# A change to a kernel

A Trainium2 kernel in raw Bass. Each change is traced through the code before it is run; then its result is given, and at the end why.

## The inputs

The reference program's inputs, by name, type and shape:

~~~text
x: float32 [6250, 256]
src: int32 [200000]
dst: int32 [200000]
L0_gnn_W: float32 [256, 256]
L0_gnn_att_src: float32 [4, 64]
L0_gnn_att_dst: float32 [4, 64]
L0_mix_W_qkv: float32 [256, 768]
L0_mix_b_qkv: float32 [768]
L0_mix_W_out: float32 [256, 256]
L0_mix_b_out: float32 [256]
L0_ffn_Wr: float32 [256, 8]
L0_ffn_br: float32 [8]
L0_ffn_W1: float32 [8, 256, 256]
L0_ffn_b1: float32 [8, 256]
L0_ffn_g1: float32 [8, 256]
L0_ffn_be1: float32 [8, 256]
L0_ffn_m1: float32 [8, 256]
L0_ffn_v1: float32 [8, 256]
L0_ffn_W2: float32 [8, 256, 256]
L0_ffn_b2: float32 [8, 256]
L0_ffn_g2: float32 [8, 256]
L0_ffn_be2: float32 [8, 256]
L0_ffn_m2: float32 [8, 256]
L0_ffn_v2: float32 [8, 256]
L0_ffn_Wo: float32 [8, 256, 256]
L0_ffn_bo: float32 [8, 256]
~~~

## The kernel

This version passes the check below. Parts that the changes do not touch are left out, as marked.

~~~python
from contextlib import ExitStack
import numpy as np
import concourse.bass as bass
from concourse import mybir
ALU = mybir.AluOpType
ACT = mybir.ActivationFunctionType
AX = mybir.AxisListType.X
F32 = mybir.dt.float32
BF16 = mybir.dt.bfloat16
I32 = mybir.dt.int32
I16 = mybir.dt.int16
P = 128
N, D = 6250, 256
HEADS, HD = 4, 64
# ... lines 15 to 17 left out
CH = 4
GE = CH * P
NG = -(-EDGES // GE)
NX = NB - 1
SV = 8
# ... lines 23 to 39 left out
E, LN_EPS, BN_EPS, DIV_EPS, NORM_EPS = 8, 1e-5, 1e-3, 1e-7, 1e-12
# ... lines 41 to 44 left out
SLOPE = 0.2
ONE = 1
# ... lines 47 to 95 left out
def prepare(nc, io, dr, K):
    with ExitStack() as ctx:
# ... lines 98 to 132 left out
        ps_l = m.ps("ps_last", [P, 2 * GE], BF16)
# ... lines 134 to 151 left out
        def whole(c):
            return slice(c * IB, (c + 1) * IB)
        def nodes(ap, b, n):
            return ap[b * P:(b + n) * P, :].rearrange("(j p) c -> p j c", p=P)
        with nc.Block() as block:
# ... lines 157 to 204 left out
            def _(pe):
# ... lines 206 to 228 left out
                def turn_lists(t):
# ... lines 230 to 239 left out
                    for j in range(CH):
                        mm = pe.transpose(ps_l[:, j * P:j * P + r], lastf[0:r, j * P:(j + 1) * P], K.cstb[0:r, 0:r])
# ... lines 242 to 294 left out
            def _(act):
# ... lines 296 to 310 left out
                def lists_out(t):
                    r = rows[t]
                    act.wait_ge(last_t, t + 1)
                    act.copy(K.last[:, t * GE:t * GE + r * CH].rearrange("p (v j) -> p j v", j=CH),
                             ps_l[:, 0:GE].rearrange("p (j v) -> p j v", j=CH)[:, :, 0:r]).then_inc(lastc_d, 1)
# ... lines 316 to 331 left out
            def _(dve):
# ... lines 333 to 370 left out
                def less_mean(w, sums, done):
                    dve.scalar_tensor_tensor(w, bc(sums, 1, 2), -1.0 / D, w, ALU.mult, ALU.add).then_inc(done, 1)
# ... lines 373 to 380 left out
                def groups():
                    dve.wait_ge(summed, 1)
                    link(dve.tensor_copy(blkf[:], ps_g[:, 0:NVT]))
                    link(dve.tensor_tensor(grp[:], nv[:], blkf[:], ALU.subtract))
# ... lines 385 to 422 left out
                def spreads(t):
                    r = rows[t]
                    at = slice(t * GE, t * GE + r * CH)
                    dve.wait_ge(rel_t, t + 1)
                    dve.tensor_tensor(K.rel[:, at].rearrange("p (v j) -> p j v", j=CH),
                                      ps_r[:].rearrange("p (j v) -> p j v", j=CH)[:, :, 0:r],
                                      bc(base[:, t * P:t * P + r], 1, CH), ALU.subtract).then_inc(rel_d, 1)
                def centre(i):
# ... lines 431 to 435 left out
                    for kh in range(2):
                        link(dve.tensor_scalar(w[:, kh, :], wqkv[:, kh, i * D:(i + 1) * D],
                                               mean[:, 3 * i + kh:3 * i + kh + 1], None, ALU.subtract))
                    link(dve.tensor_scalar(b[:], bqkv[:, i * D:(i + 1) * D],
                                           mean[:, 3 * i + 2:3 * i + 3], None, ALU.subtract))
# ... lines 441 to 444 left out
                def batch_norms(part):
# ... lines 446 to 452 left out
                    link(dve.tensor_tensor(bnp[:, 0:2, :], bnp[:, 0:2, :], bnp[:, 6:8, :], ALU.subtract))
# ... lines 454 to 526 left out
def attend(nc, io, dr, K):
    with ExitStack() as ctx:
# ... lines 529 to 535 left out
        hot_t = m.sb("hot_t", [P, SV, CH * P], BF16)
# ... lines 537 to 540 left out
        asrc = m.sb("asrc", [P, CH, HEADS, SV])
# ... lines 542 to 545 left out
        pair = m.sb("pair", [P, 3, 2 * HEADS, SV], BF16)
# ... lines 547 to 551 left out
        sc = m.sb("sc", [P, SV * CH * HEADS])
        w = m.sb("w", [P, SV * CH, HEADS])
        ps_t, ps_fml, ps_q, ps_v = (m.ps(n, [P, 512]) for n in ("ps_at", "ps_fml", "ps_q", "ps_v"))
        NM = 3 * HEADS + 1
        FF, FM = CH * HEADS * SV, CH * HEADS * SV + SV * NM
        ps_f, ps_m, ps_l = ps_fml[:, 0:FF], ps_fml[:, FF:FM], ps_fml[:, FM:FM + SV * CH * 2 * HEADS]
        iota = ps_v[:, 0:P]
        w_v = ps_v[:, P:P + SV * CH * HEADS].rearrange("p (c h) -> p c h", h=HEADS)
        fo_v = ps_v[:, P + SV * CH * HEADS:P + SV * CH * HEADS + HEADS * SV]
        xb = m.sb("xb", [P, 2, D])
        kn, kk = m.sb("kn", [P, 2, D]), m.sb("kk", [P, MW])
        xnk = m.sb("xnk", [P, 2, D])
        ats = m.sb("k_xn_sums", [P, 2, D])
        diag = [ats[:, 0, q * P:(q + 1) * P] for q in range(2)]
        std, rstd = K.rs[:, 0, :], K.rs[:, 1, :]
        ks, col, root = m.sb("ks", [P, 4, 2]), m.sb("k_sums", [P, 4]), m.sb("k_root", [P, 4])
        one = m.sb("one", [P, 1])
        small = m.sb("small_a", [P, 6, IB])
        first_in = m.sem("first_nodes_in")
        q2t, q4t, mixed = kn[:, 0, :].rearrange("p (k n) -> p k n", n=P), kn[:, 1, :].rearrange("p (k n) -> p k n", n=P), kk
        xb_in, mix_out, xk_in, xn_in, xr_in = m.sem("xb_in"), K.mix_out, m.sem("xk_in"), m.sem("xn_in"), m.sem("x_rows_in")
        bq_in = m.sem("bq_in")
        ps_o = [m.ps(f"ps_o{i}", [P, 2 * CH * P], BF16) for i in range(2)]
        ps_y = [m.ps(f"ps_y{i}", [P, 512]) for i in range(2)]
        got = [m.sem(f"gathered{q}") for q in range(2)]
        settled, settled_act = K.att["settled_a"], K.att["settled_act"]
        dl_in = m.sem("dlist_in")
        (hot_d, dbig_d, step_d, at_d, fmax_d, ft_d, tail_d, sm_d, loaded, gone_d, sv_d, mx_d, run_d,
         saved, old1, old_d, z_d, lk_d, fa_d, fo_d, ho_d, ht_d, look_d, s1_d, s2_d, s3_d, s4_d, w_d,
         vo_d, qt_d, q2_d, q4_d, mix_d, mixc_d, hotw_d, ya_d, msum_d, tp1_d, tp2_d, tp3_d, pp_d, z1_d, lk1_d,
         y_d, py_d, sc_d, acc_d, as_d, iota_d, wv_d, fov_d,
         k_d, kb_d, k2_d, kr1_d, kr_d, kn_d, ka_d, kas_d, col_d, one_d, root_d, kv_d, kvs_d, lim_d, rec_d, kv1_d,
         fq1_d, fq2_d, froot_d, fq3_d, base_d, dg_d) = (K.att[n] for n in ATTEND_COUNTS)
        YV = CH - 1
        SN, S0, S1, S2 = 1, 1, 1 + HEADS * SV, 1 + 2 * HEADS * SV
        def hv(t, at):
            return t[:, at:at + HEADS * SV].rearrange("p (h v) -> p h v", v=SV)
        def following(q, i, n):
            return 1 - q, i + q, lambda k: n(k) + k
        def steps(body):
            for s in range(NS):
                body(s % 2, s // 2, lambda k, s=s: s * k)
        def pair_at(s):
            return PRE + s if s < FIN else None
        def mixes(s):
            n, double = s - FIN - 1, NB - (NS - FIN - 1)
            if n < 0:
                return ()
            return (2 * n, 2 * n + 1) if n < double else (n + double,)
        def first_mix(s):
            return mixes(s)[0] if len(mixes(s)) == 2 else None
        def last_mix(s):
            return mixes(s)[-1] if mixes(s) else None
        def visits_in(s):
            return min(SV, NG + NX - s * SV)
        def seen(s):
            return s * SV
        def first_bank(p):
            return (ps_y[1], ps_t)[p % 2]
        assert sum(map(visits_in, range(NS))) == NG + NX
        def width(p):
            return min(2, NB - 2 * p)
        assert sum(len(mixes(s)) for s in range(NS)) == NB and mixes(NS - 1)[-1] == NB - 1
        FREE = (NS - 1)
        assert FREE * SV - NX >= NG + 1 - RING // 2
        with nc.Block() as block:
            @block.gpsimd
            def _(pool):
# ... lines 620 to 700 left out
                    plain_in(p + 1)
                steps(body)
                sp.wait_ge(mix_out, 16 + 16 * NB)
                sp.wait_ge(first_in, 16)
            @block.scalar
            def _(act):
                def scaled(q, i, n):
                    act.wait_ge(dl_in, n(16 * HEADS) + 16 * HEADS)
                    act.wait_ge(step_d, ONE + n(2))
                    act.mul(dbig[:], dlist[:], BIG).then_inc(dbig_d, 1)
                def visits(n):
                    words = []
                    for k in range(2):
                        words.append(nc.values_load(K.slot[0:1, bass.ds(n(2) + k, 1)], engines=[act.engine], min_val=0, max_val=(1 << 16) - 1,
                                                    skip_runtime_bounds_check_because="four slots of four bits"))
                        yield
                    need = []
                    for v in (visits_in(n(1)) - 2, visits_in(n(1)) - 1):
                        need.append([act.value_load(K.need[k][0:1, bass.ds(n(SV) + v, 1)], min_val=16 * CH, max_val=16 * CH * NGP) for k in range(2)])
                        yield
                    slot = [nc.s_assert_within(act.snap((words[v // 4] >> (4 * (v % 4))) & (RING - 1)), 0, RING - 1,
                                               skip_runtime_bounds_check_because="four bits") for v in range(SV)]
                    for v in range(SV):
                        act.to_reg(slot[v])
                        if v % 4 == 3:
                            ahead["step"] = slot, need
                            yield
                def turned(p, n):
                    act.wait_ge(ho_d, ONE + n(SV // 2) + (p + 1))
                    act.copy(hot_t[:, 2 * p:2 * p + 2, :].rearrange("p v n -> p (v n)"), ps_o[p % 2][:]).then_inc(ht_d, 1)
# ... lines 731 to 737 stand in the diff
                                act.wait_ge(got[k], need[v > 0][k])
# ... lines 739 to 745 stand in the diff
                    if n(1) == FIN:
                        act.wait_ge(col_d, ONE + KP)
                        act.activation(root[:, 0:2], col[:, 2:4], ACT.Sqrt).then_inc(root_d, 1)
                    if early is not None:
                        fourth(early, (0, 1, 2))
                        diagonal(late)
                    turned(2, n)
                    if keyed is not None:
                        square(keyed)
                    turned(3, n)
                    if keyed is not None:
                        normed(keyed)
                    for v in range(2):
                        widen(v, q, n)
                    if early is not None:
                        mix_copy(early)
                    act.wait_ge(fa_d, ONE + n(1) + 1)
                    act.wait_ge(acc_d, ONE + seen(n(1)))
# ... lines 764 to 775 stand in the diff
                            mul = act.activation(y[v % 2][:, YV, at],
                                                 xg[:, bass.ds(slot[v], 1), YV, at].rearrange("p o c -> p (o c)"), ACT.Copy,
                                                 scale=w[:, v * CH + YV, h:h + 1])
                        mul.then_inc(ya_d, 1)
                        if 1 <= v <= 6 and n(1) < NS - 1:
                            if v == 1:
                                after = visits(following(q, i, n)[2])
                            next(after)
                        if v == visits_in(n(1)) - 1 < 6 and n(1) < NS - 1:
                            for _ in after:
                                pass
                        if late is not None and v < 3:
                            fourth(late, (v,))
                        if v == 3 and FIN <= n(1) < NS - 1:
                            diagonal(mixes(n(1) + 1)[0])
                        if v == 0 and n(1) == NS - 1:
                            act.wait_ge(first_in, 16)
                            act.activation(small[:, 2, :].unsqueeze(2), K.t7[:, :, D + 1:D + 2], ACT.Sqrt).then_inc(froot_d, 1)
                        if late is not None and v == 5:
                            mix_copy(late)
                def square(p):
                    bank = first_bank(p) if p < PRE else ps_q
                    act.wait_ge(kb_d, ONE + p + 1)
                    for k in range(width(p)):
                        at = bank[:, k * D:(k + 1) * D]
                        sq = act.activation(at, at, ACT.Square, accum_out=ks[:, 0, k:k + 1])
                    sq.then_inc(k2_d, 1)
                def normed(p):
                    bank = first_bank(p) if p < PRE else ps_q
                    act.wait_ge(kr_d, ONE + p + 1)
                    act.wait_ge(ka_d, ONE + p)
                    for k in range(width(p)):
                        at = bank[:, k * D:(k + 1) * D]
                        act.activation(kn[:, k, :], at, ACT.Copy, scale=ks[:, 3, k:k + 1])
                        sq = act.activation(kk[:, k * D:(k + 1) * D], at, ACT.Square, scale=ks[:, 2, k:k + 1])
# ... lines 811 to 825 left out
                    if b > 1:
                        act.wait_ge(qt_d, ONE + b - 1)
                    act.activation(diag[b % 2], K.cst[:, C_ID:C_ID + P], ACT.Copy, scale=std[:, b:b + 1]).then_inc(dg_d, 1)
                def mix_copy(b):
                    act.wait_ge(mix_d, ONE + b + 1)
                    act.copy(mixed[:, 0:D + 2], ps_q[:, 0:D + 2]).then_inc(mixc_d, 1)
                def widen(v, q, n):
                    act.wait_ge(hot_d, ONE + n(4) + 4)
                    act.wait_ge(py_d, ONE + seen(n(1)) + max(v - 1, 0))
                    act.copy(hotw[v % 2][:], hot[q][:, v, :, :]).then_inc(hotw_d, 1)
                ahead = {}
                for _ in visits(lambda k: 0):
                    pass
                scaled(0, 0, lambda k: 0)
                square(0)
                for p in range(PRE):
                    normed(p)
                    if p + 1 < PRE:
                        square(p + 1)
                steps(body)
            @block.tensor
            def _(pe):
                ident = K.cst[:, C_ID:C_ID + P]
                def turn(p, q, n):
                    pe.wait_ge(hot_d, ONE + n(4) + 4)
                    pe.wait_ge(ht_d, ONE + n(SV // 2) + max(p - 1, 0))
                    for v in (2 * p, 2 * p + 1):
                        for j in range(CH):
                            at = (v % 2 * CH + j) * P
                            mm = pe.transpose(ps_o[p % 2][:, at:at + P], hot[q][:, v, j, :], K.cstb[:, 0:P])
                    mm.then_inc(ho_d, 1)
                def body(q, i, n):
                    pe.wait_ge(fmax_d, ONE + n(1))
                    pe.wait_ge(as_d, ONE + n(1) + 1)
                    for j in range(CH):
                        pe.transpose(ps_t[0:HEADS * SV, j * P:(j + 1) * P],
                                     asrc[:, j, :, :].rearrange("p h v -> p (h v)"), ident).then_inc(at_d, 1)
                    for p in range(2):
                        turn(p, q, n)
                    keyed, early, late = pair_at(n(1)), first_mix(n(1)), last_mix(n(1))
                    pe.wait_ge(fmax_d, ONE + n(1) + 1)
                    pe.wait_ge(tail_d, ONE + n(2))
                    settle(pe, settled)
                    for j in range(CH):
                        pe.transpose(ps_f[:, j * HEADS * SV:(j + 1) * HEADS * SV], fmax[:, j * P:(j + 1) * P],
                                     ident[0:HEADS * SV, 0:HEADS * SV]).then_inc(ft_d, 1)
                    if keyed is not None:
                        keys(keyed)
                    if n(1) == FIN:
                        values()
                    if early is not None:
                        queries(early)
                        values_of(early)
                    elif late is not None:
                        queries(late)
                    pe.wait_ge(tp3_d, ONE + n(1) + 1)
                    pe.wait_ge(sv_d, ONE + n(1))
                    for v in range(SV):
                        for j in range(CH):
                            mm = pe.matmul(ps_m[:, v * NM:(v + 1) * NM], hot[q][:, v, j, :], tail[:, v, j, :],
                                           start=(j == 0), stop=(j == CH - 1))
                    mm.then_inc(sm_d, 1)
                    for p in range(2, SV // 2):
                        turn(p, q, n)
# ... lines 890 to 896 stand in the diff
                        for j in range(CH):
                            c = v * CH + j
# ... lines 899 to 905 stand in the diff
                    if early is not None:
                        queries(late)
                    if late is not None:
                        values_of(late)
                    for v in range(visits_in(n(1))):
                        pe.wait_ge(hotw_d, ONE + seen(n(1)) + (v + 1))
                        pe.wait_ge(y_d, ONE + seen(n(1)) + (v + 1))
                        pe.wait_ge(acc_d, ONE + seen(n(1)) + max(v - 1, 0))
                        for j in range(CH):
                            if j == YV:
                                pe.wait_ge(ya_d, ONE + seen(n(1)) + (v + 1))
                            mm = pe.matmul(ps_y[v % 2][:, 0:RW], hotw[v % 2][:, j, :], y[v % 2][:, j, :],
                                           start=(j == 0), stop=(j == CH - 1))
                        mm.then_inc(py_d, 1)
                        if late is not None and v == 3:
                            mix(late)
                def keys(p):
                    bank = first_bank(p) if p < PRE else ps_q
                    pe.wait_ge(xk_in, 16 * p + 16)
                    if p < PRE:
                        pe.wait_ge(kn_d, ONE + max(p - 1, 0))
                    else:
                        pe.wait_ge(kas_d, ONE + p)
                    for k in range(width(p)):
                        for kh in range(2):
                            mm = pe.matmul(bank[:, k * D:(k + 1) * D], xb[:, k, kh * P:(kh + 1) * P], K.wk[:, kh, :],
                                           start=(kh == 0), stop=(kh == 1))
                    mm.then_inc(k_d, 1)
                def gram(p):
                    pe.wait_ge(xn_in, 16 * p + 16)
# ... lines 936 to 991 left out
            def _(dve):
# ... lines 993 to 997 left out
                def build(part, q, at):
                    k = SV // 4
                    if at == NVT * CH:
                        return
                    rel = K.rel[:, bass.ds(at + part * (k * CH), k * CH)]
                    dve.tensor_tensor(hot[q][:, part * k:(part + 1) * k, :, :].rearrange("p v j n -> p (v j) n"),
                                      bc(iota, 1, k * CH), bc(rel, 2, P), ALU.is_equal).then_inc(hot_d, 1)
                dve.memset(one[:], 1.0).then_inc(one_d, 1)
                dve.memset(K.kvw[:, :, D:D + 1], 1.0).then_inc(kv1_d, 1)
                def visits(n):
                    words = [nc.values_load(row[0:1, bass.ds(n(2) + k, 1)], engines=[dve.engine], min_val=0, max_val=(1 << 24) - 1,
                                            skip_runtime_bounds_check_because="four blocks of six bits, four slots of four")
                             for row in (K.blk, K.slot) for k in range(2)]
                    blk = [nc.s_assert_within(dve.snap((words[v // 4] >> (6 * (v % 4))) & 63), 0, NB - 1, skip_runtime_bounds_check_because="destinations are nodes")
                           for v in range(SV)]
                    slot = [nc.s_assert_within(dve.snap((words[2 + v // 4] >> (4 * (v % 4))) & (RING - 1)), 0, RING - 1, skip_runtime_bounds_check_because="four bits")
                            for v in range(SV)]
                    yield
                    for v in range(SV):
                        dve.to_reg(blk[v])
                        dve.to_reg(slot[v])
                        ahead["step"] = blk, slot
                        yield
                def shift(n):
                    dve.wait_ge(dbig_d, ONE + n(1) + 2)
                    dve.memset(step_[:, 0:1], 0.0).then_inc(step_d, 1)
                    dve.tensor_tensor(step_[:, 1:GE], dbig[:, 0:GE - 1], dbig[:, 1:GE], ALU.subtract).then_inc(step_d, 1)
                def body(q, i, n):
                    nxt = 1 - q, n(SV * CH) + SV * CH
                    blk, slot = ahead["step"]
                    last = K.last[:, bass.ds(n(SV * CH), SV * CH)].rearrange("p (v j) -> p v j", j=CH)
                    dve.wait_ge(sm_d, ONE + n(1))
                    dve.tensor_copy(tail[:, :, :, 3 * HEADS], last).then_inc(tail_d, 1)
                    dve.wait_ge(step_d, ONE + n(2) + 2)
# ... lines 1032 to 1038 stand in the diff
                                        K.acc[:, bass.ds(blk[v], 1), RW:AW].rearrange("p o s -> p s o")).then_inc(loaded, 1)
                    dve.wait_ge(ft_d, ONE + n(CH) + CH)
                    kept = ps_f[:, 0:CH * flat].rearrange("p (j h v) -> p h v j", h=HEADS, v=SV)
                    parts = [tail[:, :, :, k * HEADS:(k + 1) * HEADS] for k in range(3)]
                    dve.tensor_tensor(parts[0].rearrange("p v j h -> p h v j"), kept, bc(last, 1, HEADS), ALU.mult).then_inc(tp1_d, 1)
                    dve.tensor_tensor(tails[:, 0].rearrange("p v j h -> p h v j"), kept, bc(last, 1, HEADS), ALU.mult).then_inc(tail_d, 1)
                    dve.wait_ge(tp1_d, ONE + n(1) + 1)
                    dve.wait_ge(tail_d, ONE + n(2) + 2)
                    dve.tensor_tensor(tails[:, 1], tails[:, 0], parts[0], ALU.subtract).then_inc(msum_d, 1)
                    dve.wait_ge(msum_d, ONE + n(2) + 1)
                    dve.tensor_copy(parts[1], tails[:, 1]).then_inc(tp2_d, 1)
                    dve.wait_ge(tp2_d, ONE + n(1) + 1)
                    dve.tensor_tensor(parts[2], tails[:, 1], parts[1], ALU.subtract).then_inc(tp3_d, 1)
                    dve.wait_ge(loaded, ONE + n(SV) + SV)
                    for _ in split(1, st[:, S2:S2 + flat], n):
                        pass
                    keyed = pair_at(n(1))
                    if keyed is not None:
                        bias(keyed)
                    dve.wait_ge(sm_d, ONE + n(1) + 1)
                    pm = ps_m[:, 0:SV * NM].rearrange("p (v s) -> p v s", s=NM)
                    dve.tensor_reduce(zz[:, 2, :].rearrange("p (h v) -> p h v", v=SV),
                                      pm[:, :, 0:3 * HEADS].rearrange("p v (k h) -> p h v k", h=HEADS), AX, ALU.add).then_inc(msum_d, 1)
                    dve.tensor_scalar(gone[:].unsqueeze(2), pm[:, :, NM - 1:NM], -1.0, BIG, ALU.add, ALU.mult).then_inc(gone_d, 1)
                    dve.wait_ge(gone_d, ONE + n(1) + 2)
                    dve.wait_ge(msum_d, ONE + n(2) + 2)
                    dve.tensor_tensor(sv_[:].rearrange("p (h v) -> p h v", v=SV), hv(zz[:, 2, :], 0),
                                      bc(gone[:], 1, HEADS), ALU.add).then_inc(sv_d, 1)
                    dve.wait_ge(sv_d, ONE + n(1) + 1)
                    dve.tensor_tensor(sv_[:], sv_[:], st[:, S1:S1 + flat], ALU.max).then_inc(mx_d, 1)
                    dve.wait_ge(mx_d, ONE + n(1) + 1)
                    brk = K.brk[:, bass.ds(n(1), 1), :, :].rearrange("p o h v -> p (o h v)")
                    dve.tensor_tensor_scan(st[:, SN:SN + flat], brk, sv_[:], -BIG, ALU.add, ALU.max).then_inc(run_d, 1)
                    dve.wait_ge(run_d, ONE + n(1) + 1)
                    def save(v):
                        dve.tensor_scalar(K.acc[:, bass.ds(blk[v], 1), RW:TW].rearrange("p o s -> p s o"),
                                          hv(st, SN)[:, :, v:v + 1], 1.0, None, ALU.mult).then_inc(saved, 1)
                    dve.tensor_tensor(zz[:, 1, :], st[:, SN:SN + flat], st[:, S2:S2 + flat], ALU.add).then_inc(z1_d, 1)
                    dve.tensor_tensor(zz[:, 0, :], st[:, SN - 1:SN - 1 + flat], brk, ALU.add).then_inc(old1, 1)
                    dve.wait_ge(z1_d, ONE + n(1) + 1)
                    dve.scalar_tensor_tensor(zz[:, 1, :], zz[:, 1, :], SLOPE, zz[:, 1, :], ALU.mult, ALU.max).then_inc(lk1_d, 1)
                    dve.wait_ge(old1, ONE + n(1) + 1)
                    dve.tensor_tensor(zz[:, 0, :], zz[:, 0, :], st[:, S1:S1 + flat], ALU.max).then_inc(old_d, 1)
                    dve.wait_ge(lk1_d, ONE + n(1) + 1)
                    link = split(0, zz[:, 1, :], n)
                    next(link)
                    dve.wait_ge(old_d, ONE + n(1) + 1)
                    dve.tensor_tensor(zz[:, 0, :], zz[:, 0, :], st[:, S2:S2 + flat], ALU.add).then_inc(z_d, 1)
                    next(link)
                    dve.wait_ge(z_d, ONE + n(1) + 1)
                    dve.scalar_tensor_tensor(zz[:, 0, :], zz[:, 0, :], SLOPE, zz[:, 0, :], ALU.mult, ALU.max).then_inc(lk_d, 1)
                    next(link)
                    dve.wait_ge(lk_d, ONE + n(1) + 1)
                    dve.wait_ge(fo_d, ONE + n(1))
                    dve.tensor_tensor(zz[:, 3, :], zz[:, 0, :], zz[:, 1, :], ALU.subtract).then_inc(fa_d, 1)
                    next(link)
                    save(visits_in(n(1)) - 1)
                    dve.wait_ge(hotw_d, ONE + seen(n(1)))
                    if n(1) < NS - 1:
                        build(1, *nxt)
                    if keyed is not None:
# ... lines 1100 to 1121 stand in the diff
                        if v < last_visit:
                            dve.wait_ge(py_d, ONE + seen(n(1)) + max(v - 1, 0))
# ... lines 1124 to 1129 stand in the diff
                            next(after)
                            build(0, *nxt)
                            for _ in range(3):
                                next(after)
                        elif v == 1:
                            first_scales()
                            first_bases(0, 3)
                        elif v == 2 and n(1) == NS - 1:
                            first_bases(3, 5)
                        elif v == 3 and n(1) == NS - 1:
                            first_bases(5, IB)
                        elif 2 <= v <= 6 and n(1) < NS - 1:
                            next(after)
                        if v == last_visit and n(1) < NS - 1:
                            shift(following(q, i, n)[2])
                        if v > 0:
                            scale(v - 1, blk[v - 1], n)
                            if v == 1 and keyed is not None:
                                dve.wait_ge(py_d, ONE + seen(n(1)) + 1)
                                columns(keyed)
                            add_up(v - 1, blk[v - 1], n)
                        if v == 2 and keyed is not None:
                            sums_up(keyed)
                        if v == 2 and n(1) == FIN:
                            values()
                def first_scales():
                    dve.wait_ge(first_in, 16)
                    dve.tensor_tensor(small[:, 0, :], rstd[:, 0:IB], rstd[:, 0:IB], ALU.mult).then_inc(fq1_d, 1)
                    dve.wait_ge(fq1_d, ONE + 1)
                    dve.tensor_tensor(small[:, 3, :].unsqueeze(2), K.t7[:, :, D:D + 1], small[:, 0, :].unsqueeze(2), ALU.mult).then_inc(fq1_d, 1)
# ... lines 1160 to 1179 left out
                def bias(p):
# ... lines 1181 to 1183 left out
                    for k in range(n):
                        at = bank[:, k * D:(k + 1) * D]
                        biased = dve.scalar_tensor_tensor(at, at, rstd[:, 2 * p + k:2 * p + k + 1], K.bk[:], ALU.mult, ALU.add)
# ... lines 1187 to 1206 left out
                def sums_up(p):
                    dve.wait_ge(ka_d, ONE + p + 1)
                    at = ps_q[:].rearrange("p (k c) -> p k c", c=D)
                    if p == 0:
                        dve.tensor_copy(ats[:], at).then_inc(kas_d, 1)
                    else:
                        dve.wait_ge(kas_d, ONE + p)
                        dve.tensor_tensor(ats[:], ats[:], at, ALU.add).then_inc(kas_d, 1)
# ... lines 1215 to 1229 left out
                def split(k, src, n):
                    part = [pair[:, t, k * HEADS:(k + 1) * HEADS, :].rearrange("p h v -> p (h v)") for t in range(3)]
                    rest, done = pair_rest[:, k, :], 8 if k == 0 else 4
                    yield dve.tensor_copy(part[0], src).then_inc(pp_d, 1)
                    dve.wait_ge(pp_d, ONE + n(8) + (done - 3))
                    yield dve.tensor_tensor(rest, src, part[0], ALU.subtract).then_inc(pp_d, 1)
                    dve.wait_ge(pp_d, ONE + n(8) + (done - 2))
                    yield dve.tensor_copy(part[1], rest).then_inc(pp_d, 1)
                    dve.wait_ge(pp_d, ONE + n(8) + (done - 1))
                    yield dve.tensor_tensor(part[2], rest, part[1], ALU.subtract).then_inc(pp_d, 1)
# ... lines 1240 to 1268 left out
def experts(nc, io, dr, K):
    with ExitStack() as ctx:
# ... lines 1271 to 1291 left out
        S = K.exp
        HALF = (IB + 1) // 2
        NPR = 2 * IB
        HB = 8
# ... lines 1296 to 1310 left out
        def zt_at(q, kh, half):
            return zt[q][:, kh, half * HN:(half + 1) * HN]
# ... lines 1313 to 1336 left out
        with nc.Block() as block:
            @block.sync
            def _(sp):
# ... lines 1340 to 1350 left out
                def expert(e, q, t):
                    if e == E - 1:
# ... lines 1353 to 1356 left out
                        for lo, hi in ((0, HALF), (HALF, IB)) if last else ((0, IB),):
# ... lines 1358 to 1374 left out
            def _(pe):
# ... lines 1376 to 1391 left out
                def expert(e, q, t):
# ... lines 1393 to 1396 left out
                    if first:
                        turns(q, t, 0, HALF)
                    pe.wait_ge(w_in[e], 48)
                    done = t(E * HB) + (e * HB)
                    for layer in range(2):
                        wl, src = ((w1, zt[q]), (w2, h1))[layer]
                        for half in range(2):
                            if first and layer == 0:
                                if half == 1:
                                    turns(q, t, HALF, IB)
                                pe.wait_ge(S["node_reads"], ONE + (IB if half else HALF))
                            for mh in range(2):
                                g = layer * 4 + half * 2 + mh
                                pe.wait_ge(S["hidden_done"], ONE + done + (g + 1))
                                if layer == 1 and mh == 0:
                                    pe.wait_ge(S["hidden_done"], ONE + done + (4 + half * 2 + 2))
                                for kh in range(2):
                                    mm = pe.matmul(ps_h[g % 4][:, 0:HN], wl[:, kh, e, mh * P:(mh + 1) * P],
                                                   src[:, kh, half * HN:(half + 1) * HN], start=(kh == 0), stop=(kh == 1))
# ... lines 1416 to 1429 left out
                def in_seven(e, q, t):
                    u = unit(e, t)
                    s = in_blocks(u)
                    def block(bank, weights, nodes):
                        pe.matmul(ps_h[bank][:, 0:HN], weights, nodes, start=True, stop=True).then_inc(S["block_products"], 1)
# ... lines 1435 to 1454 left out
                    for half in range(2):
                        if half == 1:
                            pe.wait_ge(S["hidden_done"], ONE + u * HB + 8)
                        for mh in range(2):
                            for kh in range(2):
                                mm = pe.matmul(ps_h[LATER_BANK[2 * half + mh]][:, 0:HN], w2[:, kh, e, mh * P:(mh + 1) * P],
                                               h1[:, kh, half * HN:(half + 1) * HN], start=(kh == 0), stop=(kh == 1))
# ... lines 1462 to 1466 left out
            def _(act):
                def product(k, j, t):
                    act.wait_ge(S["node_products"], ONE + t(NPR) + ((k - 3) * IB + j + 1))
                def shares_exp(t):
                    act.wait_ge(S["lg_less"], ONE + t(1) + 1)
                    act.activation(lg[:], lg[:], ACT.Exp).then_inc(S["lg_exp"], 1)
# ... lines 1473 to 1487 left out
                def expert(e, q, t):
                    done = t(E * HB) + (e * HB)
# ... lines 1490 to 1493 left out
                    if first:
                        for k, at in enumerate((slice(0, HALF), slice(HALF, IB))):
                            act.wait_ge(S["half_var"], ONE + k + 1)
                            act.activation(small[:, 9, at], small[:, 8, at], ACT.Sqrt).then_inc(S["half_std"], 1)
                            if k == 0:
                                turned(q, t, 0, HALF)
                    for layer in range(2):
                        for half in range(2):
                            if first and layer == 0 and half == 1:
                                turned(q, t, HALF, IB)
                            for mh in range(2):
                                g = layer * 4 + half * 2 + mh
                                act.wait_ge(S["hidden_products"], ONE + done + (g + 1))
                                c = 2 * e + mh
                                act.activation((h1, h2)[layer][:, mh, half * HN:(half + 1) * HN], ps_h[g % 4][:, 0:HN],
# ... lines 1509 to 1512 left out
                def in_seven(e, q, t):
                    u = unit(e, t)
                    s = in_blocks(u)
                    def relu(layer, half, mh, src):
                        c = 2 * e + mh
                        act.activation((h1, h2)[layer][:, mh, half * HN:(half + 1) * HN], src, ACT.Relu,
# ... lines 1519 to 1521 left out
                    for half, mh, joins in ((0, 0, 1), (1, 1, 3), (0, 1, 4), (1, 0, 5)):
                        act.wait_ge(S["joined"], ONE + JOINS * s + joins)
                        relu(0, half, mh, h1[:, mh, half * HN:(half + 1) * HN])
# ... lines 1525 to 1528 left out
                    for half in range(2):
                        for mh in range(2):
                            act.wait_ge(S["hidden_products"], ONE + products_before(u) + 2 * half + mh + 1)
                            relu(1, half, mh, ps_h[LATER_BANK[2 * half + mh]][:, 0:HN])
                stages(act, node, expert)
            @block.vector
            def _(dve):
# ... lines 1536 to 1545 left out
                def shares(t):
                    at = slice(t(IB), t(IB) + IB)
                    step("den_done", t, dve.reciprocal(den[:].unsqueeze(3), K.acc[:, at, 0:RW].rearrange("p j (h c) -> p j h c", c=HC)[:, :, :, HD:HC]))
                def first_nodes(q, t):
# ... lines 1550 to 1556 left out
                    def half_norm(k, lo, hi):
# ... lines 1558 to 1560 left out
                        for j in range(lo, hi):
                            dve.tensor_scalar(x7[:, :, j, :], yb[q][:, j, :].rearrange("p (k c) -> p k c", c=P), mv[:, j, 0:1], small[:, 9, j:j + 1],
                                              ALU.subtract, ALU.mult).then_inc(S["zn_done"], 1)
                    for j in range(IB):
# ... lines 1565 to 1569 left out
                        if j == HALF - 1:
                            half_var(0, 0, HALF)
                        if j == HALF:
                            half_norm(0, 0, HALF)
                    half_var(1, HALF, IB)
                    half_norm(1, HALF, IB)
                def node(k, q, t, before):
# ... lines 1577 to 1590 left out
                    elif k == 1:
                        dve.wait_ge(S["stored"], ONE + before(1))
                        yield from rows_of(q, t, 0, HALF)
                    elif k == 2:
                        yield from rows_of(q, t, HALF, IB)
# ... lines 1596 to 1603 left out
                    elif k == 3:
# ... lines 1605 to 1607 left out
                        for j in range(IB):
                            dve.tensor_scalar(x7[:, :, j, :], yb[q][:, j, :].rearrange("p (k c) -> p k c", c=P), mv[:, j, 0:1], small[:, 9, j:j + 1],
                                              ALU.subtract, ALU.mult).then_inc(S["zn_done"], 1)
# ... lines 1611 to 1652 left out
                def weight_sums():
# ... lines 1654 to 1657 left out
                    dve.tensor_tensor(S2, S1, w1_at(0, 0), ALU.subtract).then_inc(S["weight_sums"], 1)
                    dve.wait_ge(S["weight_sums"], ONE + 2)
                    dve.tensor_tensor(S4, w1_at(1, 0), S2, ALU.subtract).then_inc(S["weight_sums"], 1)
                def last_weight_sum():
                    dve.wait_ge(S["hidden_products"], ONE + (START - 1) * HB + 4)
                    dve.tensor_tensor(w1_at(0, 1), w1_at(0, 0), w1_at(0, 1), ALU.subtract).then_inc(S["weight_sums"], 1)
                def node_sums(q, t):
                    dve.wait_ge(S["turned"], ONE + t(1))
                    dve.tensor_tensor(T1, zt_at(q, 0, 1), zt_at(q, 0, 0), ALU.subtract).then_inc(S["input_sums"], 1)
                    dve.wait_ge(S["input_sums"], ONE + t(4) + 1)
                    dve.tensor_tensor(T2, zt_at(q, 1, 1), T1, ALU.subtract).then_inc(S["input_sums"], 1)
                    dve.tensor_tensor(zt_at(q, 0, 1), zt_at(q, 1, 1), zt_at(q, 0, 1), ALU.subtract).then_inc(S["input_sums"], 1)
                    dve.wait_ge(S["input_sums"], ONE + t(4) + 3)
                    dve.tensor_tensor(T4, zt_at(q, 1, 0), T2, ALU.subtract).then_inc(S["input_sums"], 1)
                def less_max(t):
                    step("lg_max", t, dve.tensor_reduce(small[:, 3, :], lg[:], AX, ALU.max))
                    dve.tensor_tensor(lg[:], lg[:], bc(small[:, 3, :], 2, E), ALU.subtract).then_inc(S["lg_less"], 1)
                def weights(q, t):
                    dve.wait_ge(S["lg_exp"], ONE + t(1) + 1)
                    step("lg_sum", t, dve.tensor_reduce(small[:, 4, :], lg[:], AX, ALU.add))
                    step("lg_rec", t, dve.reciprocal(small[:, 6, :], small[:, 4, :]))
                    dve.tensor_tensor(wts[q][:], lg[:], bc(small[:, 6, :], 2, E), ALU.mult).then_inc(S["wts_done"], 1)
                def first_weights(q, t):
# ... lines 1681 to 1685 left out
                    weights(q, t)
# ... lines 1687 to 1703 left out
                def in_seven(e, q, t):
# ... lines 1705 to 1720 left out
                    if e == 0:
                        weights(q, t)
# ... lines 1723 to 1757 left out
def graph_layer(nc, io):
    with ExitStack() as ctx:
# ... lines 1760 to 1780 left out
        with ExitStack() as lists:
# ... lines 1782 to 1796 left out
            def room(at, size, form, **sizes):
                return ring[:, at:at + size].rearrange(form, **sizes)
# ... lines 1799 to 1852 left out
~~~

## The check

Each version is built for the chip and then run in the instruction-level simulator with its race detector on. The run must end, and the outputs must be finite and agree with the reference within bounds. A version can fail by a data race, a semaphore race, a deadlock, NaN or inf, wrong values, a read of memory that it has not written, or a refusal by the build. The simulator fills memory that was never written with NaN and refuses most reads of bytes that still belong to an earlier tile.

## Change 1, to the kernel above

~~~diff
--- before.py
+++ after.py
@@ -731,7 +731,7 @@
                 def body(q, i, n):
                     slot, need = ahead["step"]
                     act.wait_ge(at_d, ONE + n(CH))
-                    act.wait_ge(s1_d, ONE + n(1))
+                    act.wait_ge(s1_d, ONE + n(2))
                     for v in range(SV):
                         if v in (0, visits_in(n(1)) - 1):
                             for k in range(2):
@@ -739,7 +739,7 @@
                             settle(act, settled_act)
                         pick = act.copy(asrc[:, :, :, v], xg[:, bass.ds(slot[v], 1), :, RW:TW].rearrange("p o j h -> p (o j) h"))
                     pick.then_inc(as_d, 1)
-                    act.wait_ge(look_d, ONE + n(1))
+                    act.wait_ge(look_d, ONE + n(2))
                     for p in range(2):
                         turned(p, n)
                     keyed, early, late = pair_at(n(1)), first_mix(n(1)), last_mix(n(1))
@@ -764,12 +764,17 @@
                     act.activation(fo[:], zz[:, 3, :], ACT.Exp).then_inc(fo_d, 1)
                     if n(1) < NS - 1:
                         scaled(*following(q, i, n))
-                    act.wait_ge(s4_d, ONE + n(1) + 1)
-                    act.activation(w[:], sc[:].rearrange("p (c h) -> p c h", h=HEADS), ACT.Exp).then_inc(w_d, 1)
+                    def weights(half):
+                        at = slice(half * SV // 2 * CH, (half + 1) * SV // 2 * CH)
+                        act.wait_ge(s4_d, ONE + n(2) + half + 1)
+                        act.activation(w[:, at, :], sc[:].rearrange("p (c h) -> p c h", h=HEADS)[:, at, :], ACT.Exp).then_inc(w_d, 1)
+                    weights(0)
                     for v in range(visits_in(n(1))):
+                        if v == 1:
+                            weights(1)
                         if v >= 2:
                             widen(v, q, n)
-                        act.wait_ge(w_d, ONE + n(1) + 1)
+                        act.wait_ge(w_d, ONE + n(2) + v // (SV // 2) + 1)
                         act.wait_ge(py_d, ONE + seen(n(1)) + max(v - 1, 0))
                         for h in range(HEADS):
                             at = slice(h * HC, (h + 1) * HC)
@@ -890,7 +895,7 @@
                     if early is not None:
                         mix(early)
                     pe.wait_ge(pp_d, ONE + n(8) + 8)
-                    pe.wait_ge(s3_d, ONE + n(1))
+                    pe.wait_ge(s3_d, ONE + n(2))
                     for v in range(SV):
                         if v % 2 == 0:
                             pe.wait_ge(ht_d, ONE + n(SV // 2) + v // 2 + 1)
@@ -899,7 +904,8 @@
                             for k in range(3):
                                 mm = pe.matmul(ps_l[:, c * 8:c * 8 + 8], hot_t[:, v, j * P:(j + 1) * P], pair[:, k, :, v],
                                                start=(k == 0), stop=(k == 2))
-                    mm.then_inc(look_d, 1)
+                        if v % (SV // 2) == SV // 2 - 1:
+                            mm.then_inc(look_d, 1)
                     if keyed is not None:
                         pe.wait_ge(acc_d, ONE + seen(n(1)))
                         gram(keyed)
@@ -1032,7 +1038,7 @@
                     dve.wait_ge(at_d, ONE + n(CH) + CH)
                     dve.tensor_tensor_scan(fmax[:], step_[:], ps_t[0:flat, :], -BIG, ALU.add, ALU.max).then_inc(fmax_d, 1)
                     dve.wait_ge(saved, ONE + n(1))
-                    dve.wait_ge(look_d, ONE + n(1))
+                    dve.wait_ge(look_d, ONE + n(2))
                     settle(dve, settled)
                     for v in range(SV):
                         dve.tensor_copy(st[:, S1:S1 + 2 * flat].rearrange("p (s v) -> p s v", v=SV)[:, :, v:v + 1],
@@ -1100,22 +1106,30 @@
                         scales(keyed)
                     if n(1) < NS - 1:
                         build(2, *nxt)
-                    dve.wait_ge(look_d, ONE + n(1) + 1)
                     lk = ps_l[:, 0:SV * CH * 2 * HEADS].rearrange("p (v j s) -> p v j s", j=CH, s=2 * HEADS)
                     scv = sc[:].rearrange("p (v j h) -> p v j h", j=CH, h=HEADS)
-                    dve.wait_ge(w_d, ONE + n(1))
-                    dve.tensor_tensor(scv, asrc[:].rearrange("p j h v -> p v j h"), lk[:, :, :, HEADS:2 * HEADS], ALU.add).then_inc(s1_d, 1)
-                    dve.wait_ge(s1_d, ONE + n(1) + 1)
-                    dve.scalar_tensor_tensor(sc[:], sc[:], SLOPE, sc[:], ALU.mult, ALU.max).then_inc(s2_d, 1)
-                    dve.wait_ge(s2_d, ONE + n(1) + 1)
-                    dve.tensor_tensor(scv, scv, lk[:, :, :, 0:HEADS], ALU.subtract).then_inc(s3_d, 1)
-                    dve.wait_ge(s3_d, ONE + n(1) + 1)
-                    dve.tensor_scalar(sc[:], sc[:], 0.0, None, ALU.min).then_inc(s4_d, 1)
+                    dve.wait_ge(w_d, ONE + n(2))
+                    def scores(half):
+                        vs = slice(half * SV // 2, (half + 1) * SV // 2)
+                        one_half = sc[:, half * SV // 2 * CH * HEADS:(half + 1) * SV // 2 * CH * HEADS]
+                        done = n(2) + half + 1
+                        dve.wait_ge(look_d, ONE + done)
+                        dve.tensor_tensor(scv[:, vs], asrc[:].rearrange("p j h v -> p v j h")[:, vs], lk[:, vs, :, HEADS:2 * HEADS], ALU.add).then_inc(s1_d, 1)
+                        dve.wait_ge(s1_d, ONE + done)
+                        dve.scalar_tensor_tensor(one_half, one_half, SLOPE, one_half, ALU.mult, ALU.max).then_inc(s2_d, 1)
+                        dve.wait_ge(s2_d, ONE + done)
+                        dve.tensor_tensor(scv[:, vs], scv[:, vs], lk[:, vs, :, 0:HEADS], ALU.subtract).then_inc(s3_d, 1)
+                        dve.wait_ge(s3_d, ONE + done)
+                        dve.tensor_scalar(one_half, one_half, 0.0, None, ALU.min).then_inc(s4_d, 1)
+                    def weights(half):
+                        at = slice(half * SV // 2 * CH, (half + 1) * SV // 2 * CH)
+                        dve.wait_ge(w_d, ONE + n(2) + half + 1)
+                        dve.tensor_copy(w_v[:, at, :], w[:, at, :]).then_inc(wv_d, 1)
+                        dve.wait_ge(wv_d, ONE + n(2) + half + 1)
+                    scores(0)
                     dve.wait_ge(fo_d, ONE + n(1) + 1)
                     dve.tensor_copy(fo_v, fo[:]).then_inc(fov_d, 1)
-                    dve.wait_ge(w_d, ONE + n(1) + 1)
-                    dve.tensor_copy(w_v, w[:]).then_inc(wv_d, 1)
-                    dve.wait_ge(wv_d, ONE + n(1) + 1)
+                    weights(0)
                     dve.wait_ge(fov_d, ONE + n(1) + 1)
                     last_visit = visits_in(n(1))
                     for v in range(last_visit + 1):
@@ -1124,6 +1138,10 @@
                             dve.tensor_tensor(y[v % 2][:, 0:YV].rearrange("p j (h c) -> p j h c", c=HC),
                                               xg[:, bass.ds(slot[v], 1), 0:YV, 0:RW].rearrange("p o j (h c) -> p (o j) h c", c=HC),
                                               bc(w_v[:, v * CH:v * CH + YV, :], 3, HC), ALU.mult).then_inc(y_d, 1)
+                        if v == 0:
+                            scores(1)
+                        if v == 1:
+                            weights(1)
                         if v == 1 and n(1) < NS - 1:
                             after = visits(following(q, i, n)[2])
                             build(3, *nxt)
~~~

### Trace

**Step 1. The hunks.**
- ACT `body`: the waits on `s1_d` and `look_d` change from `n(1)` to `n(2)`.
- ACT: the one Exp from `sc` to `w` becomes `weights(0)` and `weights(1)`, the latter at v == 1. Each increments `w_d`, and the wait on `w_d` inside the loop depends on v.
- PE: `s3_d` changes to `n(2)`, and `look_d` is incremented after v = 3 and after v = 7. The target is `ps_l`, part of `ps_fml`.
- DVE, before the `st` loads: `look_d` changes to `n(2)`.
- DVE: the four score operations become `scores(half)` over `sc`, `asrc` and `lk`. The copy into `w_v` (in `ps_v`) becomes `weights(half)`.
- DVE loop: `scores(1)` after y at v = 0, and `weights(1)` after y at v = 1.

**Step 2. Slices and shapes.** With SV = 8, CH = 4, HEADS = 4, the expression `half * SV // 2 * CH` gives 0 and 16, and the upper ends are 16 and 32. `w[:, at, :]` therefore has 16 rows of 4, and `sc` viewed as (c h) is cut alike. `one_half` is columns 0:64 and 64:128. `scv[:, vs]` takes v 0:4 or 4:8, [P,4,4,4], and the `asrc` and `lk` operands match it. The first score operation has one SBUF input and one PSUM input, as does the third. The Trainium skill allows VectorE one tensor input from PSUM, so these are legal.

**Step 3. Counts.** For s = 0 the base is ONE = 1.
- `look_d` reaches 2 after v = 3 and 3 after v = 7. DVE waits ONE + done = 2, then 3.
- `s1_d` to `s4_d` go 2, 3, each incremented by DVE alone.
- `w_d`: ACT waits `s4_d` ≥ 2 and makes `w_d` 2, then 3 from the second half. DVE `weights` waits 2, then 3. ACT's loop waits 1 + 0 + v//4 + 1: 2 for v = 0..3 and 3 for v = 4..7.

For s = 5 the base is 11: the waits on the previous step use `ONE + n(2)` = 11, and the new values are 12 and 13. The last step follows the same formula. Each count has one incrementing engine, and each next increment comes after the wait on the one before. Whether the names in `ATTEND_COUNTS` carry totals elsewhere is in left-out lines.

**Step 4. Can the new order hang?** DVE `scores(1)` at v = 0 needs `look_d` = 3. PE needs `ht_d` for pairs 2 and 3 before v = 4 and v = 6. ACT does `turned(2, n)` and `turned(3, n)` before `fa_d` and before `weights(0)`, so they do not depend on scores. ACT `weights(1)` at v = 1 needs `s4_d` = 3, from `scores(1)`, which DVE issues after y of visit 0. That y needs `weights(0)` only. ACT's v = 0 waits on `w_d` = 2 and `py_d` at seen + 0, which is old. PE's visit 0 needs `y_d` and `ya_d` of visit 0, both available. DVE `weights(1)` then waits for `w_d` = 3, which ACT gives at its v = 1 before any wait on later y.

At v = 0 ACT may run `fourth(late, (0,))`, whose waits are left out. Its printed feed, `queries(late)`, is issued by PE before the visit loop. No cycle shows in the printed lines.

A short last step is harmless: the code places `mix_copy(late)` at v == 5, so at least six visits are present there, and `weights(1)` at v == 1 is always reached.

**Step 5. Reuse of `sc`, `w`, `asrc`, `w_v`.**
- `sc`: the next step's write waits `w_d` ≥ `ONE + n(2)`, after both Exp reads of the previous step.
- `asrc`: ACT refills it after `s1_d` ≥ `ONE + n(2)`, after both halves have been read.
- `w`: the next `weights(0)` on ACT waits for the next `s4_d`, which DVE issues after its `wv_d` waits of this step.
- `w_v`: y for v = 0..3 reads rows 0..15, after `wv_d` = 2. Rows 16..31 are first read at v = 4, after the second wait at v = 1.
- Bank `ps_v`: the printed accesses are `iota`, `w_v` and `fo_v` by DVE, and the second copy stays on DVE.

No unordered pair remains among these four.

**Step 6. Bank of `ps_l`.** `ps_fml` is `m.ps(n, [P, 512])`, 512 fp32 columns, 2 KiB, one bank. FF = 4·4·8 = 128 and NM = 13, so FM = 128 + 104 = 232. `ps_l` is columns 232:488. Visits 0..3 occupy 232:360 and visits 4..7 occupy 360:488. Both halves lie in one bank and in all four quadrants.

Question: can PE write the second half while DVE reads the first? PE after v = 3 does `mm.then_inc(look_d, 1)` and goes on to v = 4, whose wait is `pe.wait_ge(ht_d, ONE + n(SV // 2) + v // 2 + 1)`. That is met by ACT's `turned(2, n)`. Then come 12 matmuls per visit into `ps_l[:, c * 8:c * 8 + 8]` with c = 16..31.

Meanwhile DVE `scores(0)` passes `look_d` ≥ 2 and issues the first `tensor_tensor`, reading `lk[:, 0:4, :, 4:8]`, and later the `subtract`, reading `lk[:, 0:4, :, 0:4]`.

PE has no wait on `s1_d` or `s3_d` of this step before v = 4; its `s3_d` wait, `ONE + n(2)`, concerns the previous step. DVE has no wait for `look_d` = 3 before `scores(0)`. The ACT link `ht_d` says only that `hot_t` is copied. So nothing orders PE's writes of columns 360:488 against DVE's reads of 232:360.

The addresses are disjoint, but the Trainium skill's PSUM page says two engines on one bank and quadrant at once collide whatever the columns, that the hardware does not stall, and that the reader mostly gets wrong data.

**Step 7. Was that bank guarded before?** The old `dve.wait_ge(look_d, ONE + n(1) + 1)` stood after all eight visits, so reads followed the whole write. The bank's other phases are also closed: `ps_m` matmuls wait `tp3_d`, after the DVE reads of `ps_f`; `ps_l` matmuls wait `pp_d` at n(8)+8, after the `ps_m` reads; the next `ps_f` waits `fmax_d`, after this step's scores. The split is the only place where two engines are left in it at once.

**Step 8. Accumulation bits.** Each c group is three matmuls with `start=(k == 0)`, run one after another. A later start clears bits, not data, so the finished first half keeps its values. This one holds.

**Step 9. Weighing.** Counts, slices, reuse and progress hold. The fault is the pair of Step 6: PE writing visits 4..7 and DVE reading visits 0..3 in the bank `ps_fml`, unordered in every step. Overlap in time is likely, since PE's next work follows the very increment that releases DVE. It would escape only if DVE always arrives late and the detector judges by time, or if it compares addresses only. The forecast is a PSUM bank conflict reported as a race.

Verdict before the run: it fails with a data race (chance of passing: 14 in 100).

### Result

The version failed with a data race.

~~~text
PsumBankConflict: PSUM bank conflict (core 0): DVE READ(ps_fml) and the earlier PE WRITE(ps_fml) both use PSUM bank 1, partitions 0-31, and nothing orders them: the earlier instruction is PE instruction #367 and engine DVE is only synchronized with PE instructions through #341.
Prior Instruction I-34244 :  PE Matmult out=[dt.float32@ps_fml_set+424:[[512, 128], [1, 8]]] in=[dt.bfloat16@pair_set+70:[[192, 128], [8, 8]], dt.bfloat16@hot_t_set+3072:[[4096, 128], [1, 128]]] start_tensor_calc=False stop_tensor_calc=False tile_size=(128, 128) tile_position=(0, 0) 
Current Instruction I-49823 : DVE TensorTensor wait:S[looked_up]>=2 out=[dt.float32@sc_set:[[128, 128], [1, 64]]] in=[dt.float32@asrc_set:[[128, 128], [1, 4], [8, 16]], dt.float32@ps_fml_set+236:[[512, 128], [8, 16], [1, 4]]] op=AluOpType.add  update:S[score_z]++1
~~~

## Trying a fix

Step 6 found this. PE #367 writes `ps_fml` from column 424, in the second half; DVE reads from 236 after looked_up ≥ 2, in the first half. Bank 1 needs an edge from the first `s3_d` to v = 4; all eight banks are already named, so PE waits there.

~~~diff
--- before.py
+++ after.py
@@ -896,6 +896,7 @@
                         mix(early)
                     pe.wait_ge(pp_d, ONE + n(8) + 8)
-                    pe.wait_ge(s3_d, ONE + n(2))
                     for v in range(SV):
+                        if v % (SV // 2) == 0:
+                            pe.wait_ge(s3_d, ONE + n(2) + v // (SV // 2))
                         if v % 2 == 0:
                             pe.wait_ge(ht_d, ONE + n(SV // 2) + v // 2 + 1)
~~~

The first half's `s3_d` comes after both of its reads of `ps_l`, and the second `look_d` follows the new wait, so the engines alternate in the bank. `scores(0)` needs only the first `look_d` and the previous step's weights, so no cycle shows. The remaining risk is in left-out lines: a wait ahead of `scores(0)` that needs PE's `gram`, a stale count on a doubled semaphore, or another conflict that the first one hid. Chance of passing: 84 in 100.

The patched version passed the check.

The run confirms that the wait removes the conflict and that no other fault showed under this check; the patched version was not run on a chip. The patch cures the fault: each half of `ps_l` is read before PE writes on in that bank. It gives up the overlap of PE's visits 4 to 7 with DVE's reads in `scores(0)`, and keeps the split of scores and weights.

## Why change 1 failed

The deciding rule is the Trainium skill's PSUM page: accesses of two engines to one bank and quadrant must be kept apart, whatever the addresses, and the check enforces it. In the kernel before the change, one `look_d` increment after visit 7, and DVE's wait for it, protected the reads. On a chip, overlapping accesses raise `PSUM_COLLISION` and mostly return wrong read data. That overlap is likely here; not run.

The trace in hindsight. The trace's forecast was right, for the right cause.

Step 3 is false in "each next increment comes after the wait on the one before". In change 1, `look_d` goes from 2 to 3 on PE with no DVE wait required in between. As a count this is harmless, because the second increment is ordered after the first; the harm is in the bank. In the patched version the `s3_d` wait puts the second increment after DVE's wait for the first.

Steps 3 and 4 rested partly on left-out lines: the totals in `ATTEND_COUNTS`, the waits of `fourth`, and at least six visits inferred from `mix_copy(late)`. The patched version keeps the split counts, so under this check it settles the doubts about progress and reuse.

To carry over. When a completion signal is split so that a reader starts on half of a PSUM result, check whether the writer's remaining half lies in the same bank and 32-partition quadrant. If it does, order the reads against those writes, because disjoint columns do not keep the accesses of two engines apart.
